# A change to a kernel

A Trainium2 kernel in raw Bass. Each change is traced through the code before it is run; then its result is given, and at the end why.

## The inputs

From the reference program:

~~~python
kernel_name = 'mk_decoder_preln_d1_seqx_r8_1fa57f'
~~~

The reference program's inputs, by name, type and shape:

~~~text
x: float32 [8, 128, 512]
ctx_4096: float32 [8, 128, 512]
mask_BxSxS2_bk0: bool [8, 128, 128]
L0_attn_freqs_cos: float32 [1, 64]
L0_attn_freqs_sin: float32 [1, 64]
L0_attn_wq: float32 [4096, 512]
L0_attn_wk: float32 [1024, 512]
L0_attn_wv: float32 [1024, 512]
L0_attn_wo: float32 [512, 4096]
L0_attn_k_cache: float32 [128, 32, 8, 128]
L0_attn_v_cache: float32 [128, 32, 8, 128]
L0_attn_block_idx: int32 [16]
L0_xattn_position_bias: float32 [32, 128, 128]
L0_xattn_ln_weight: float32 [512]
L0_xattn_w_q: float32 [4096, 512]
L0_xattn_w_k: float32 [4096, 512]
L0_xattn_w_v: float32 [4096, 512]
L0_xattn_w_out: float32 [512, 4096]
L0_ffn_W1: float32 [512, 2048]
L0_ffn_b1: float32 [2048]
L0_ffn_W2: float32 [2048, 512]
L0_ffn_b2: float32 [512]
~~~

## The kernel

This version passes the check below. Parts that the changes do not touch are left out, as marked.

~~~python
from contextlib import ExitStack
import concourse.bass as bass
from concourse import mybir
F32 = mybir.dt.float32
F32R = mybir.dt.float32r
U8 = mybir.dt.uint8
I32 = mybir.dt.int32
ALU = mybir.AluOpType
ACT = mybir.ActivationFunctionType
AX_X = mybir.AxisListType.X
P = 128
B, D = 8, 512
C = D // P
TOK = B * P
HALF = TOK // 2
# ... lines 16 to 22 left out
FF = 4 * D
NF = FF // P
UNITS = 2 * NH
NG = NF // 2
HALF_S = [0, 1, 2, 3, 4, 6, 8, 10]
LATE_S = [5, 7, 9, 11, 12, 13, 14, 15]
# ... lines 29 to 32 left out
def decoder_layer(nc, x, ctxT, mask, fcos, fsin, wq, wk, wv, wo, kc, vc, bidx,
                  xbias, lnw, xwq, xwk, xwv, xwo, w1, b1, w2, b2, out):
    with ExitStack() as ctx:
# ... lines 36 to 39 left out
        def sem(name):
            return ctx.enter_context(nc.semaphore(name))
        xacc = sb(ctx, "xacc", [P, B, D])
        xT_hi, xT_lo = pair(ctx, "xT", [P, C, TOK])
        ident = sb(ctx, "ident", [P, P])
        stats = sb(ctx, "stats", [P, B, 6])
# ... lines 46 to 80 left out
        with ExitStack() as ph:
# ... lines 82 to 92 left out
            xwo_hi, xwo_lo = pair(ph, "xwo", [P, 2, D])
            anykey = sb(ph, "anykey", [P, B])
# ... lines 95 to 98 left out
            with ExitStack() as pro:
                xn2 = sb(pro, "xn2", [P, B, D])
# ... lines 101 to 106 left out
        def at(name, offset, shape, dt=F32):
            return nc.alloc_sbuf_tensor_at(name, shape, dt, offset=offset)
        def pair_at(name, offset, shape):
            size = 4
            for n in shape[1:]:
                size *= n
            return at(name + "_hi", offset, shape, F32R), at(name + "_lo", offset + size, shape, F32R)
        xB_hi, xB_lo = pair_at("xB", 32896, [P, 4, 2, HALF])
        xS_hi, xS_lo = pair_at("xS", 66848, [P, 3, 2, HALF])
        we_raw = at("we_raw", 91424, [P, 2, C, P])
        we_hi, we_lo = pair_at("we", 95520, [P, 3, C, P])
        w2_hi, w2_lo = pair_at("w2", 107808, [P, 2, D])
# ... lines 119 to 125 stand in the diff
        hid = at("hid", 193824, [P, 2, HALF])
        hid_hi, hid_lo = pair_at("hidden", 197920, [P, 2, HALF])
# ... lines 128 to 134 stand in the diff
        hid1_lo = at("hid1_lo", 167200, [P, 2, NF, P], F32R)
        finite = at("finite", 187680, [P, 2, D], I32)
        ysum = at("ysum", 191776, [P, 2, D])
        bank = ctx.enter_context(nc.psum_tensor("bank", [P, 8, 512], F32))
        s_x = [sem(f"x_then_w2again_in{b}") for b in range(B)]
        s_rope_in, s_idx_in = sem("rope_in"), sem("idx_in")
        s_kcache, s_vcache = sem("kcache_in"), sem("vcache_in")
        s_kvraw = [sem(f"kvraw_in{i}") for i in range(2)]
        s_ident = sem("ident_made")
        s_dve, s_pool = sem("dve_chain"), sem("pool_chain")
        L = {}
        for p in (1, 2, 3):
            for e in ("stat", "sqrt", "xn", "tr", "hi", "lo"):
                L[p, e] = sem(f"ln{p}_{e}")
        s_rope = sem("rope_made")
        s_kvhi, s_kvlo, s_kvmm, s_knew, s_ktr, s_kvev = (sem(n) for n in (
            "kv_hi_made", "kv_lo_made", "kv_product", "knew_roped", "knew_transposed", "kv_evacuated"))
        s_wqraw = [sem(f"wqraw_in{i}") for i in range(2)]
        s_woraw = [sem(f"woraw_in{i}") for i in range(2)]
        s_xl, s_factor = sem("centred_weighted"), sem("factors_made")
        a_rot1, c_r1, c_s1 = sem("a_rot_products"), sem("c_reciprocal"), sem("c_score_hi")
        a = {n: sem("a_" + n) for n in (
            "Khi", "Klo", "Vhi", "Vlo", "rot", "wqhi", "wqlo", "wohi", "wolo", "S", "max", "exp", "tr",
            "pThi", "pTlo", "pv", "oThi", "oTlo", "q", "qhi", "qlo", "rinv", "wo", "y")}
        s_ctx, s_mask, s_lnw = [sem(f"ctx_in{i}") for i in range(2)], sem("mask_in"), sem("lnw_in")
        s_xb = sem("residual_and_bias")
        s_chi, s_clo, s_neg, s_any = sem("ctx_hi_made"), sem("ctx_lo_made"), sem("negmask_made"), sem("anykey_made")
        s_xraw = {n: [sem(f"x{n}raw_in{i}") for i in range(2)] for n in ("q", "k", "o", "bias")}
        s_xvraw = sem("xvraw_in")
        LAST1 = 4 * UNITS
        c = {n: sem("c_" + n) for n in (
            "qwhi", "qwlo", "kwhi", "kwlo", "vwhi", "vwlo", "owhi", "owlo", "comb", "S", "score", "max", "exp",
# ... lines 167 to 173 stand in the diff
                   "p1": "wqhi", "u2": "wqlo", "u4": "wohi", "c12": "wolo", "c22": "rot",
                   "c11": "wo", "u3": "y", "c21": "Khi", "g12": "Klo", "g22": "Vhi", "hid": "Vlo",
                   "S0": "S", "S": "max", "T": "exp", "xf": "tr", "Thi": "pThi", "Tlo": "pTlo"}
        a_total = {"q": UNITS, "qhi": UNITS, "qlo": UNITS, "rinv": UNITS, "oThi": UNITS, "oTlo": UNITS, "pv": UNITS,
                   "wqhi": NH, "wqlo": NH, "wohi": NH, "wolo": NH, "rot": NH,
                   "Khi": NH // 2, "Klo": NH // 2, "Vhi": NH // 2, "Vlo": NH // 2, "S": LAST1, "wo": LAST1, "y": LAST1, "max": LAST1, "exp": LAST1,
                   "tr": KT * UNITS, "pThi": KT * UNITS, "pTlo": KT * UNITS}
        f = {n: sem("f_" + n) for n in (
            "wehi", "welo", "wlhi", "wllo", "w2hi", "w2lo",
            "hhi", "hlo", "y0", "ahi", "alo", "alo2", "g1hi", "g1lo", "y1", "sum", "finite", "fin")}
        f0 = {n: 0 for n in f}
        for n, was in f_after.items():
            f[n], f0[n] = a[was], a_total[was]
        s_out = sem("out_written")
# ... lines 188 to 195 left out
        E_bank = [bank[:, i, :] for i in range(2)]
# ... lines 197 to 201 left out
        def p4_bank(g):
            return L_bank if g < NG - 1 else E_bank[0]
# ... lines 204 to 209 left out
        def _(sp):
# ... lines 211 to 213 left out
            for b in range(4):
                sp.dma_start(xacc[:, b, :], x[b]).then_inc(s_x[b], 16)
            for h in range(2):
                sp.dma_start(wq_raw[:, h], wq[h]).then_inc(s_wqraw[h], 16)
            for b in range(4, B):
                sp.dma_start(xacc[:, b, :], x[b]).then_inc(s_x[b], 16)
# ... lines 220 to 258 left out
            for ch in range(C):
# ... lines 260 to 262 left out
                elif ch >= 2:
                    sp.wait_ge(s_clo, ch - 1)
                sp.dma_start(c_raw[:, ch % 2, :], ctxT[:, ch, :]).then_inc(s_ctx[ch % 2], 16)
            sp.wait_ge(a["S"], LAST1)
# ... lines 267 to 270 left out
            for h in range(2):
                sp.dma_start(bias_sb[:, h], xbias[h]).then_inc(s_xraw["bias"][h], 16)
            sp.dma_start(xwk_raw[:, 1], xwk[1]).then_inc(s_xraw["k"][1], 16)
            sp.dma_start(xwq_raw[:, 1], xwq[1]).then_inc(s_xraw["q"][1], 16)
            sp.wait_ge(a["wo"], LAST1)
# ... lines 276 to 280 left out
            def c_load(it, u):
# ... lines 282 to 285 left out
                if not static or h + 2 < NH:
# ... lines 287 to 293 left out
                    sp.dma_start(bias_sb[:, hp], xbias[bass.ds(h + 2, 1)].rearrange("a p n -> (a p) n"))\
                      .then_inc(s_xraw["bias"][hp], 16)
# ... lines 296 to 308 left out
            def early(g):
                if g >= 2:
                    sp.wait_ge(f["wehi"], f0["wehi"] + g - 1)
                    sp.wait_ge(f["welo"], f0["welo"] + g - 1)
                sp.dma_start(we_raw[:, g % 2], w1[2 * g]).then_inc(s_weraw[g % 2], 16)
            def second(s_):
                if s_ >= 2:
                    sp.wait_ge(f["w2hi"], f0["w2hi"] + s_ - 1)
# ... lines 317 to 335 stand in the diff
            second(1)
            for n in range(NF):
                sp.dma_start(b1_sb[:, n:n + 1], b1[n]).then_inc(s_b1, 16)
# ... lines 339 to 344 stand in the diff
            second(3)
# ... lines 346 to 362 stand in the diff
                sp.dma_start(out[b], xacc[:, b, :]).then_inc(s_out, 16)
            sp.wait_ge(s_out, 16 * B)
        @block.gpsimd
        def _(pool):
            g = nc.gpsimd
            chain = [0]
            def link(ins):
                chain[0] += 1
                ins.then_inc(s_pool, 1)
                pool.wait_ge(s_pool, chain[0])
            link(g.memset(ident[:, :], 0.0))
# ... lines 374 to 389 left out
            def split_wq(h, hp, loads, first=False):
                rotate(None if first else h, hp, loads).then_inc(a_rot1, 1)
                pool.wait_ge(a_rot1, h + 1)
                g.tensor_tensor(wq_rot[:, :, :], wq_cos[:, :, :], wq_sin[:, :, :], ALU.add).then_inc(a["rot"], 1)
                pool.wait_ge(a["wqhi"], h + 1)
                pool.wait_ge(a["rot"], h + 1)
                g.tensor_tensor(wq_lo[:, hp], wq_rot[:, :, :], wq_hi[:, hp], ALU.subtract).then_inc(a["wqlo"], 1)
            def split_lo(dst, raw, hi, hi_sem, h, lo_sem):
                pool.wait_ge(hi_sem, h + 1)
                g.tensor_tensor(dst, raw, hi, ALU.subtract).then_inc(lo_sem, 1)
# ... lines 400 to 403 left out
            def a_step(it, u):
# ... lines 405 to 409 left out
                if isinstance(h, int) and UNITS - 6 <= it * 8 + u < UNITS - 2:
                    ch = it * 8 + u - (UNITS - 6)
# ... lines 412 to 423 left out
            g.tensor_scalar(negmask[:, :, :], mask_sb[:, :, :], -NEG, NEG, ALU.mult, ALU.add).then_inc(s_neg, 1)
            def bias_mask(n, half, hp, loads):
                pool.wait_ge(s_xraw["bias"][hp], loads)
                g.tensor_tensor(comb[:, half], bias_sb[:, hp].unsqueeze(1).to_broadcast([P, 4, P]),
                                negmask[:, 4 * half:4 * half + 4, :], ALU.add).then_inc(c["comb"], 1)
            pool.wait_ge(s_neg, 1)
            pool.wait_ge(a["wo"], LAST1)
# ... lines 431 to 453 left out
            def early_lo(g):
                pool.wait_ge(f["wehi"], f0["wehi"] + g + 1)
                g_ = g % 3
                nc.gpsimd.tensor_tensor(we_lo[:, g_], we_raw[:, g % 2], we_hi[:, g_], ALU.subtract)\
                  .then_inc(f["welo"], 1)
            def second_lo(s_):
                pool.wait_ge(f["w2hi"], f0["w2hi"] + s_ + 1)
# ... lines 461 to 479 stand in the diff
            early_lo(2)
# ... lines 481 to 507 stand in the diff
            s = nc.scalar
            def copy(dst, src):
                return s.activation(dst, src, ACT.Copy)
            def ln_sqrt(p, cnt):
                tiles = slice(4 * ((cnt - 1) // (2 if p == 2 else 1)), 4 * ((cnt - 1) // (2 if p == 2 else 1)) + 4)
                act.wait_ge(L[p, "stat"], cnt)
                s.activation(nrm[:, 1, tiles], nrm[:, 0, tiles], ACT.Sqrt).then_inc(L[p, "sqrt"], 1)
            def ln_hi(p, half):
                for b in range(4 * half, 4 * half + 4):
                    act.wait_ge(L[p, "tr"], b + 1)
                    copy(xT_hi[:, :, b * P:(b + 1) * P],
                         bank[:, ln_bank(p, b), :].rearrange("p (c n) -> p c n", c=C)).then_inc(L[p, "hi"], 1)
            def ln_scale(half):
                for b in range(4 * half, 4 * half + 4):
                    act.wait_ge(s_xl, b + 1)
                    act.wait_ge(s_factor, half + 1)
                    s.activation(xn2[:, b, :], xn2[:, b, :], ACT.Copy, scale=nrm[:, 6, b:b + 1])\
                     .then_inc(L[2, "xn"], 1)
            def kv_split(m):
# ... lines 527 to 529 left out
                copy(kv_stage[m % 2][0][:, :, :], kv_raw[:, m % 2]).then_inc(s_kvhi, 1)
# ... lines 531 to 540 left out
            def wq_split(h, hp):
                act.wait_ge(a["rot"], h + 1)
                copy(wq_hi[:, hp], wq_rot[:, :, :]).then_inc(a["wqhi"], 1)
            def raw_split(hi, raw, in_sem, loads, out_sem):
                act.wait_ge(in_sem, loads)
                copy(hi, raw).then_inc(out_sem, 1)
            def kv_group(grp, slot):
                act.wait_ge(s_kcache, 16 * TOPK)
                act.wait_ge(s_vcache, 16 * TOPK)
                copy(K_hi[:, slot].rearrange("p (b t) -> p b t", t=BLOCK), K_all[:, :, grp, :]).then_inc(a["Khi"], 1)
                copy(V_hi[:, slot], V_all[:, :, bass.ds(grp * P, P)] if not isinstance(grp, int)
                     else V_all[:, :, grp * P:(grp + 1) * P]).then_inc(a["Vhi"], 1)
            def exps(n, slot, i):
                act.wait_ge(a["max"], 4 * n + i + 1)
                s.activation(prob[:, slot, i, :].rearrange("p (a t) -> p a t", a=2), S_bank[i % 2], ACT.Exp,
                             bias=negmax[:, slot, i:i + 1], scale=1.0,
                             accum_out=rowsum[:, slot, i:i + 1]).then_inc(a["exp"], 1)
            def q_evac(n, k, cnt):
                act.wait_ge(a["q"], cnt)
                copy(q_hi[:, k], M_bank).then_inc(a["qhi"], 1)
# ... lines 561 to 580 left out
            def a_step(it, u):
# ... lines 582 to 611 left out
                if static and UNITS - 6 <= n < UNITS - 2:
                    ch = n - (UNITS - 6)
# ... lines 614 to 629 left out
            def c_exps(n, slot):
                for i in range(4):
                    act.wait_ge(c["max"], n + 1)
                    s.activation(xprob[:, slot, i, :], xscore[:, slot, i, :], ACT.Exp,
                                 bias=negmax[:, slot, i:i + 1], scale=1.0,
# ... lines 635 to 644 left out
            def early_hi(g):
                if g >= 3:
                    act.wait_ge(f["P2"], f0["P2"] + g - 2)
                raw_split(we_hi[:, g % 3], we_raw[:, g % 2], s_weraw[g % 2], 16 * (g // 2 + 1), f["wehi"])
            def second_hi(s_):
                if s_ >= 2:
                    act.wait_ge(f["y0"], f0["y0"] + s_ - 1)
                raw_split(w2_hi[:, s_ % 2], w2_raw[:, s_ % 2], s_w2raw[s_ % 2], 16 * (s_ // 2 + 1), f["w2hi"])
# ... lines 653 to 671 left out
            def c_step(it, u):
# ... lines 673 to 677 left out
                copy(xpT[:, :, 0, :], XT_bank.rearrange("p (t n) -> p t n", t=4)).then_inc(c["pThi"], 1)
# ... lines 679 to 687 left out
                if more2:
                    act.wait_ge(c["q"], n + 3)
                    copy(xq_hi[:, k], XQ_bank).then_inc(c["qhi"], 1)
# ... lines 691 to 693 left out
                copy(xo[:, 0], XO_bank[:, :, 0:P]).then_inc(c["ohi"], 1)
                act.wait_ge(c["osum"], n + 1)
                copy(xoT_hi[:, k].rearrange("p (t n) -> p t n", t=4), xo[:, 1]).then_inc(c["oThi"], 1)
# ... lines 697 to 707 left out
                if static and n == UNITS - 2:
                    early_hi(0)
                    early_hi(1)
                    second_hi(0)
                if static and n == UNITS - 1:
                    early_hi(2)
                    second_hi(1)
            c_step(0, 0)
            with act.Fori(0, 14) as it:
                for u in range(1, 5):
                    c_step(it, u)
            for u in range(1, 8):
                c_step(14, u)
            def late_hi(g):
# ... lines 722 to 728 stand in the diff
                src = bank[:, ln_bank(3, b), :]
                copy(xB_hi[:, 0:2, :, cols], src.rearrange("p (k c n) -> p k c n", k=2, c=2)).then_inc(L[3, "hi"], 1)
                copy(xf[:, 0, :, cols], src.rearrange("p (c n) -> p c n", c=C)).then_inc(f["xf"], 1)
            def x_second(b):
                act.wait_ge(L[3, "tr"], b + 1)
                cols = slice((b - 4) * P, (b - 3) * P)
                src = bank[:, ln_bank(3, b), :].rearrange("p (c n) -> p c n", c=C)
                copy(xB_hi[:, 2, :, cols], src[:, 2:4, :]).then_inc(L[3, "hi"], 1)
                copy(xf[:, 1, :, cols], src).then_inc(f["xf"], 1)
            def t_hi(n, dst, src):
                act.wait_ge(f["T"], f0["T"] + n)
                copy(dst, src).then_inc(f["Thi"], 1)
            def p1_copy(g):
                act.wait_ge(f["P1"], f0["P1"] + g + 1)
                if g >= 5:
                    act.wait_ge(f["u4"], f0["u4"] + g - 4)
                    act.wait_ge(f["u3"], f0["u3"] + g - 4)
                copy(part[:, g % 5], E_bank[0]).then_inc(f["p1"], 1)
            def hidden_first(s_, unit, src):
                s.activation(hid[:, s_ % 2], src, ACT.Gelu_apprx_tanh, bias=b1_sb[:, unit:unit + 1],
                             scale=1.0).then_inc(f["hid"], 1)
                act.wait_ge(f["hid"], f0["hid"] + s_ + 1)
                if s_ >= 2:
                    act.wait_ge(f["y0"], f0["y0"] + s_ - 1)
                copy(hid_hi[:, s_ % 2], hid[:, s_ % 2]).then_inc(f["hhi"], 1)
            def hidden_early(g):
                act.wait_ge(f["c11"], f0["c11"] + g + 1)
# ... lines 756 to 764 stand in the diff
                             scale=1.0).then_inc(f[gone], 1)
            ln_sqrt(3, 1)
            for b in range(4):
# ... lines 768 to 813 stand in the diff
                copy(hid1_hi[:, t_ % 2, 4 * q:4 * q + 4], hid1[:, 4 * q:4 * q + 4, t_ * P:(t_ + 1) * P])\
                    .then_inc(f["g1hi"], 1)
            act.wait_ge(f["wllo"], f0["wllo"] + NG)
            act.wait_ge(f["g22"], f0["g22"] + NG)
            for q in range(4):
                for n in range(4 * q, 4 * q + 4):
# ... lines 820 to 826 left out
        def _(dve):
            v = nc.vector
            chain = [0]
            def link(ins):
                chain[0] += 1
                ins.then_inc(s_dve, 1)
                dve.wait_ge(s_dve, chain[0])
            def newton(p, cnt, sl, dst):
                dve.wait_ge(L[p, "sqrt"], cnt)
                link(v.reciprocal(nrm[:, 2, sl], nrm[:, 1, sl]))
                link(v.tensor_tensor(nrm[:, 3, sl], nrm[:, 2, sl], nrm[:, 2, sl], ALU.mult))
                link(v.tensor_tensor(nrm[:, 4, sl], nrm[:, 3, sl], nrm[:, 0, sl], ALU.mult))
                link(v.tensor_scalar(nrm[:, 3, sl], nrm[:, 4, sl], -0.5, 1.5, ALU.mult, ALU.add))
                link(v.tensor_tensor(nrm[:, dst, sl], nrm[:, 2, sl], nrm[:, 3, sl], ALU.mult))
            def ln_stats(half):
                for b in range(4 * half, 4 * half + 4):
                    last = v.bn_stats(stats[:, b, :], xacc[:, b, :])
                link(last)
            def layernorm(p, xn, half, meanwhile=None):
                sl = slice(4 * half, 4 * half + 4)
                cnt = (2 if p == 2 else 1) * half
                for b in range(4 * half, 4 * half + 4):
                    last = v.bn_aggr(meanvar[:, b, :], stats[:, b, :])
                link(last)
                v.tensor_scalar(nrm[:, 0, sl], meanvar[:, sl, 1], EPS, None, ALU.add).then_inc(L[p, "stat"], 1)
                if p == 2:
                    for b in range(4 * half, 4 * half + 4):
                        v.scalar_tensor_tensor(xn[:, b, :], xacc[:, b, :], meanvar[:, b, 0:1], lnw_sb[:, :],
                                               ALU.subtract, ALU.mult).then_inc(s_xl, 1)
                if meanwhile:
                    meanwhile()
                newton(p, cnt + 1, sl, 5)
                if p == 2:
                    link(v.tensor_tensor(nrm[:, 6, sl], nrm[:, 5, sl], nrm[:, 5, sl], ALU.mult))
                    link(v.tensor_tensor(nrm[:, 6, sl], nrm[:, 6, sl], meanvar[:, sl, 1], ALU.mult))
                    v.tensor_scalar(nrm[:, 0, sl], nrm[:, 6, sl], EPS, None, ALU.add).then_inc(L[p, "stat"], 1)
                    newton(p, cnt + 2, sl, 7)
                    v.tensor_scalar(nrm[:, 8, sl], nrm[:, 5, sl], 1.0, None, ALU.add)
                    v.scalar_tensor_tensor(nrm[:, 9, sl], meanvar[:, sl, 0], -1.0, nrm[:, 5, sl],
                                           ALU.mult, ALU.mult)
                    v.tensor_tensor(nrm[:, 6, sl], nrm[:, 5, sl], nrm[:, 7, sl], ALU.mult).then_inc(s_factor, 1)
                else:
                    for b in range(4 * half, 4 * half + 4):
                        v.tensor_scalar(xn[:, b, :], xacc[:, b, :], meanvar[:, b, 0:1],
                                        nrm[:, 5, b:b + 1], ALU.subtract, ALU.mult).then_inc(L[p, "xn"], 1)
# ... lines 872 to 1015 left out
            def c_step(it, u):
# ... lines 1017 to 1024 left out
                v.tensor_tensor(xpT[:, :, 1, :], XT_bank.rearrange("p (t n) -> p t n", t=4), xpT[:, :, 0, :],
                                ALU.subtract).then_inc(c["pTlo"], 1)
# ... lines 1027 to 1040 left out
                if more2:
                    dve.wait_ge(c["qhi"], n + 3)
                    v.tensor_tensor(xq_lo[:, k], XQ_bank, xq_hi[:, k], ALU.subtract).then_inc(c["qlo"], 1)
# ... lines 1044 to 1050 left out
                v.tensor_tensor(xo[:, 1], XO_bank[:, :, P:2 * P], xo[:, 0], ALU.add)\
# ... lines 1052 to 1055 left out
                v.tensor_tensor(xoT_lo[:, k].rearrange("p (t n) -> p t n", t=4), xo[:, 1],
                                xoT_hi[:, k].rearrange("p (t n) -> p t n", t=4),
                                ALU.subtract).then_inc(c["oTlo"], 1)
# ... lines 1059 to 1064 left out
            dve.wait_ge(c["res"], B)
# ... lines 1066 to 1068 left out
            for u in range(1, 8):
                c_step(14, u)
            dve.wait_ge(c["rinv"], UNITS)
            dve.wait_ge(c["y"], LAST1 - 4)
            ln_stats(0)
            def last_outputs():
                for i in range(4):
# ... lines 1076 to 1091 stand in the diff
                 .then_inc(f["hlo"], 1)
            def x_second_lo(b):
                dve.wait_ge(L[3, "hi"], b + 1)
                dve.wait_ge(f["xf"], f0["xf"] + b + 1)
                cols = slice((b - 4) * P, (b - 3) * P)
                v.tensor_tensor(xB_lo[:, 2, :, cols], xf[:, 1, 2:4, cols],
                                xB_hi[:, 2, :, cols], ALU.subtract).then_inc(L[3, "lo"], 1)
            def t_lo(n, dst, src, hi):
                dve.wait_ge(f["Thi"], f0["Thi"] + n)
                v.tensor_tensor(dst, src, hi, ALU.subtract).then_inc(f["Tlo"], 1)
            def c11(g):
                dve.wait_ge(f["P2"], f0["P2"] + g + 1)
# ... lines 1104 to 1131 stand in the diff
                v.tensor_tensor(part[:, g % 5], p6_bank(g), part[:, g % 5], ALU.add).then_inc(f["u2"], 1)
# ... lines 1133 to 1140 stand in the diff
                dve.wait_ge(f["u2"], f0["u2"] + g + 1)
                if g:
                    dve.wait_ge(f["g12"], f0["g12"] + g)
                v.tensor_tensor(late[:, 1], Z_bank, part[:, g % 5], ALU.add).then_inc(f["u4"], 1)
            def c22(g):
                dve.wait_ge(f["u3"], f0["u3"] + g + 1)
                if g:
                    dve.wait_ge(f["g22"], f0["g22"] + g)
                v.tensor_tensor(late[:, 2], Z_bank, late[:, 0], ALU.add).then_inc(f["c22"], 1)
            def c12(g):
                dve.wait_ge(f["P3"], f0["P3"] + g + 1)
                dve.wait_ge(f["u4"], f0["u4"] + g + 1)
# ... lines 1153 to 1160 stand in the diff
                u3(g)
                c22(g)
                if g + 4 < NG:
                    c11(g + 4)
                    h_lo(HALF_S[g + 4])
                c12(g)
                c21(g)
# ... lines 1168 to 1181 stand in the diff
                cols = slice(t_ * P, (t_ + 1) * P)
                v.tensor_tensor(hid1_lo[:, t_ % 2, 4 * q:4 * q + 4], hid1[:, 4 * q:4 * q + 4, cols],
                                hid1_hi[:, t_ % 2, 4 * q:4 * q + 4], ALU.subtract).then_inc(f["g1lo"], 1)
            def finish(b, y):
                if b >= 2:
                    dve.wait_ge(f["fin"], f0["fin"] + b - 1)
                v.tensor_scalar(finite[:, b % 2], y, 0.0, 0.0, ALU.mult, ALU.is_equal).then_inc(f["finite"], 1)
                if b == 0:
                    dve.wait_ge(s_xb, B)
                v.tensor_tensor(ysum[:, b % 2], y, xacc[:, b, :], ALU.add).then_inc(f["sum"], 1)
                dve.wait_ge(f["finite"], f0["finite"] + b + 1)
                dve.wait_ge(f["sum"], f0["sum"] + b + 1)
                v.copy_predicated(xacc[:, b, :], finite[:, b % 2], ysum[:, b % 2]).then_inc(f["fin"], 1)
# ... lines 1195 to 1201 left out
            dve.wait_ge(f["y0"], f0["y0"] + NF)
# ... lines 1203 to 1216 left out
        def _(pe):
# ... lines 1218 to 1228 left out
            def ln_transpose(p, xn, half):
                for b in range(4 * half, 4 * half + 4):
                    pe.wait_ge(L[p, "xn"], b + 1)
                    if p < 3 and b >= 4:
                        pe.wait_ge(L[p, "lo"], b - 3)
# ... lines 1234 to 1265 left out
            def scores(n, k, ks, i):
                cols = slice(i * P, (i + 1) * P)
# ... lines 1268 to 1365 left out
            def c_scores(n, k):
                pe.wait_ge(c["qlo"], n + 1)
                pe.wait_ge(c["klo"], n + 1)
                for i in range(4):
                    cols = slice(i * P, (i + 1) * P)
# ... lines 1371 to 1491 left out
            def p1(g):
                pe.wait_ge(f["welo"], f0["welo"] + g + 1)
                if g:
                    pe.wait_ge(f["p1"], f0["p1"] + g)
                product(E_bank[0], early_w(g, 0), xb(0)).then_inc(f["P1"], 1)
            def p2(g):
                if g:
                    pe.wait_ge(f["c11"], f0["c11"] + g)
                product(E_bank[1], early_w(g, 1), xb(1)).then_inc(f["P2"], 1)
            def p6(g):
                pe.wait_ge(f["wllo"], f0["wllo"] + g + 1)
                if g == 0:
                    pe.wait_ge(f["Tlo"], f0["Tlo"] + 4)
                elif g < 4:
                    pe.wait_ge(f["c21"], f0["c21"] + g)
                elif g == 4:
                    pe.wait_ge(f["p1"], f0["p1"] + NG)
                elif g == 5:
                    pe.wait_ge(f["c11"], f0["c11"] + NG)
# ... lines 1511 to 1513 left out
            def p5(g):
                if g:
                    pe.wait_ge(f["c12"], f0["c12"] + g)
                product(Z_bank, late_w(g, 1), xb(3)).then_inc(f["P5"], 1)
            def p7(g):
                if g < 4:
                    pe.wait_ge(f["u2"], f0["u2"] + g + 1)
                else:
                    pe.wait_ge(f["c21"], f0["c21"] + g)
                product(L_bank, late_w(g, 3), xs(1)).then_inc(f["P7"], 1)
            def p3(g):
                if g < NG - 1:
                    pe.wait_ge(f["c22"], f0["c22"] + g + 1)
                else:
                    pe.wait_ge(f["u3"], f0["u3"] + NG)
                product(p3_bank(g), late_w(g, 4), xb(2)).then_inc(f["P3"], 1)
            def p4(g):
                if g < NG - 1:
                    pe.wait_ge(f["u3"], f0["u3"] + g + 1)
                else:
                    pe.wait_ge(f["u2"], f0["u2"] + g)
                product(p4_bank(g), late_w(g, 0), xs(2)).then_inc(f["P4"], 1)
            def y0(s_, tiles):
                if 0 in tiles:
                    pe.wait_ge(f["hlo"], f0["hlo"] + s_ + 1)
                    pe.wait_ge(f["w2lo"], f0["w2lo"] + s_ + 1)
                for i in tiles:
                    last = mm3(Y_bank[i], [z[:, s_ % 2, i * P:(i + 1) * P] for z in (hid_hi, hid_lo)],
                               [z[:, s_ % 2, :] for z in (w2_hi, w2_lo)], s_ == 0, s_ == NF - 1)
# ... lines 1543 to 1564 stand in the diff
            for g in range(4):
                fill = 3 if g == 0 else LATE_S[g - 1]
                p6(g)
                y0(fill, FIRST)
                p5(g)
                p1(g + 4)
                p7(g)
                p2(g + 4)
                p3(g)
                y0(fill, LAST)
                p4(g)
                y0(HALF_S[g + 4], EVERY)
# ... lines 1577 to 1592 stand in the diff
            pe.wait_ge(f["u2"], f0["u2"] + NG)
            pe.wait_ge(f["c12"], f0["c12"] + NG)
            pe.wait_ge(f["c21"], f0["c21"] + NG)
            for t_ in range(4):
                for n in range(NF):
                    if n % 4 == 0:
                        pe.wait_ge(f["g1lo"], f0["g1lo"] + 4 * t_ + n // 4 + 1)
                    if t_ == 0:
                        if n % 3 == 2:
                            pe.wait_ge(f["alo2"], f0["alo2"] + n // 3 + 1)
                        else:
                            pe.wait_ge(f["alo"], f0["alo"] + n - n // 3 + 1)
                    last = mm3(Y1_bank[t_], [z[:, t_ % 2, n, :] for z in (hid1_hi, hid1_lo)],
                               [z[:, n, :] for z in (w2all_hi, w2all_lo)], n == 0, n == NF - 1)
                last.then_inc(f["y1"], 1)
def layouts(i):
# ... lines 1609 to 1612 left out
    def four_heads(w):
        return w.reshape(2, D, C, P).transpose(0, 3, 2, 1)
# ... lines 1615 to 1654 left out
~~~

## The check

Each version is built for the chip and then run in the instruction-level simulator with its race detector on. The run must end, and the outputs must be finite and agree with the reference within bounds. A version can fail by a data race, a semaphore race, a deadlock, NaN or inf, wrong values, a read of memory that it has not written, or a refusal by the build. The simulator fills memory that was never written with NaN and refuses most reads of bytes that still belong to an earlier tile.

## Change 1, to the kernel above

~~~diff
--- before.py
+++ after.py
@@ -119,7 +119,7 @@
         xn3 = at("xn3", 116000, [P, B, D])
         xf = at("xf", 132384, [P, 2, C, HALF])
         hid1 = at("hid1", 116000, [P, NF, HALF])
-        wl_f = at("wl_f", 148768, [P, 8, 2, P])
+        wl_f = [at("wl_f0", 148768, [P, 8, 2, P]), at("wl_f1", 214304, [P, 8, 2, P])]
         wl_hi, wl_lo = pair_at("wl", 156960, [P, 2, 5, 2, P])
         part = at("part", 177440, [P, 5, HALF])
         late = at("late", 187680, [P, 3, HALF])
@@ -128,7 +128,7 @@
         w2_raw = at("w2_raw", 224608, [P, 2, D])
         b1_sb = at("b1_sb", 228704, [P, NF])
         b2_sb = at("b2_sb", 222560, [P, D])
-        w2_again = at("w2_again", 206112, [P, 8, D])
+        w2_again = at("w2_again", 206112, [P, 4, D])
         w2all_hi = at("w2all_hi", 32896, [P, NF, D], F32R)
         w2all_lo = at("w2all_lo", 66848, [P, NF, D], F32R)
         hid1_hi = at("hid1_hi", 148768, [P, 2, NF, P], F32R)
@@ -167,7 +167,7 @@
             "tr", "pThi", "pTlo", "pv", "ohi", "osum", "oThi", "oTlo", "q", "qhi", "qlo", "k", "khi", "klo", "v", "vhi", "vlo",
             "rinv", "wo", "y", "res")}
         s_weraw = [sem(f"weraw_in{i}") for i in range(2)]
-        s_wlraw = sem("wlraw_in")
+        s_wlraw = [sem(f"wlraw_in{i}") for i in range(2)]
         s_w2raw = [sem(f"w2raw_in{i}") for i in range(2)]
         s_b, s_b1 = sem("b2_in"), sem("b1_in")
         f_after = {"P1": "q", "P2": "qhi", "P3": "qlo", "P4": "rinv", "P5": "oThi", "P6": "oTlo", "P7": "pv",
@@ -317,19 +317,19 @@
                     sp.wait_ge(f["w2lo"], f0["w2lo"] + s_ - 1)
                 sp.dma_start(w2_raw[:, s_ % 2], w2[Y_ORDER[s_]]).then_inc(s_w2raw[s_ % 2], 16)
             def late_weights(g):
-                if g:
-                    sp.wait_ge(f["wlhi"], f0["wlhi"] + g)
-                    sp.wait_ge(f["wllo"], f0["wllo"] + g)
-                sp.dma_start(wl_f[:, 0:4].rearrange("p (a s) c n -> p a (s c) n", a=2),
-                             w1[2 * g:2 * g + 2].rearrange("a p c n -> p a c n")).then_inc(s_wlraw, 16)
+                if g >= 2:
+                    sp.wait_ge(f["wlhi"], f0["wlhi"] + g - 1)
+                    sp.wait_ge(f["wllo"], f0["wllo"] + g - 1)
+                sp.dma_start(wl_f[g % 2][:, 0:4].rearrange("p (a s) c n -> p a (s c) n", a=2),
+                             w1[2 * g:2 * g + 2].rearrange("a p c n -> p a c n")).then_inc(s_wlraw[g % 2], 16)
             def again(n):
-                if n >= 8:
-                    sp.wait_ge(f["ahi"], f0["ahi"] + n - 7)
-                    if (n - 8) % 3 == 2:
-                        sp.wait_ge(f["alo2"], f0["alo2"] + (n - 8) // 3 + 1)
+                if n >= 4:
+                    sp.wait_ge(f["ahi"], f0["ahi"] + n - 3)
+                    if (n - 4) % 3 == 2:
+                        sp.wait_ge(f["alo2"], f0["alo2"] + (n - 4) // 3 + 1)
                     else:
-                        sp.wait_ge(f["alo"], f0["alo"] + n - 8 - (n - 8) // 3 + 1)
-                sp.dma_start(w2_again[:, n % 8], w2[n]).then_inc(s_x[n % 8], 16)
+                        sp.wait_ge(f["alo"], f0["alo"] + n - 4 - (n - 4) // 3 + 1)
+                sp.dma_start(w2_again[:, n % 4], w2[n]).then_inc(s_x[n % 4], 16)
             early(0)
             early(1)
             second(0)
@@ -339,6 +339,7 @@
             early(2)
             sp.wait_ge(c["wo"], LAST1)
             late_weights(0)
+            late_weights(1)
             sp.dma_start(b2_sb[:, :], b2.partition_broadcast(P)).then_inc(s_b, 16)
             early(3)
             second(2)
@@ -346,17 +347,17 @@
             early(4)
             second(4)
             for g in range(NG):
-                if g + 1 < NG:
-                    late_weights(g + 1)
+                if g + 2 < NG:
+                    late_weights(g + 2)
                 if g + 5 < NG:
                     early(g + 5)
-                if g < 2:
-                    for n in range(4 * g, 4 * g + 4):
+                if g == 0:
+                    for n in range(4):
                         again(n)
                 for s_ in (5 + 2 * g, 6 + 2 * g) if g < 3 else (8 + g,):
                     if s_ < NF:
                         second(s_)
-            for n in range(8, NF):
+            for n in range(4, NF):
                 again(n)
             for b in range(B):
                 sp.wait_ge(f["fin"], f0["fin"] + b + 1)
@@ -461,19 +462,20 @@
                 g.tensor_tensor(w2_lo[:, s_ % 2], w2_raw[:, s_ % 2], w2_hi[:, s_ % 2], ALU.subtract)\
                  .then_inc(f["w2lo"], 1)
             def late_sums(n):
-                pool.wait_ge(s_wlraw, 16 * (n + 1))
-                if n:
-                    pool.wait_ge(f["wlhi"], f0["wlhi"] + n)
-                    pool.wait_ge(f["wllo"], f0["wllo"] + n)
-                g.tensor_tensor(wl_f[:, 4], wl_f[:, 2], wl_f[:, 3], ALU.add).then_inc(f["S0"], 1)
-                g.tensor_tensor(wl_f[:, 6], wl_f[:, 0], wl_f[:, 2], ALU.subtract)
+                w = wl_f[n % 2]
+                pool.wait_ge(s_wlraw[n % 2], 16 * (n // 2 + 1))
+                if n >= 2:
+                    pool.wait_ge(f["wlhi"], f0["wlhi"] + n - 1)
+                    pool.wait_ge(f["wllo"], f0["wllo"] + n - 1)
+                g.tensor_tensor(w[:, 4], w[:, 2], w[:, 3], ALU.add).then_inc(f["S0"], 1)
+                g.tensor_tensor(w[:, 6], w[:, 0], w[:, 2], ALU.subtract)
                 pool.wait_ge(f["S0"], f0["S0"] + 2 * n + 1)
-                g.tensor_tensor(wl_f[:, 5], wl_f[:, 4], wl_f[:, 0], ALU.subtract).then_inc(f["S0"], 1)
+                g.tensor_tensor(w[:, 5], w[:, 4], w[:, 0], ALU.subtract).then_inc(f["S0"], 1)
                 pool.wait_ge(f["S0"], f0["S0"] + 2 * n + 2)
-                g.tensor_tensor(wl_f[:, 7], wl_f[:, 1], wl_f[:, 5], ALU.subtract).then_inc(f["S"], 1)
+                g.tensor_tensor(w[:, 7], w[:, 1], w[:, 5], ALU.subtract).then_inc(f["S"], 1)
             def late_lo(n):
                 pool.wait_ge(f["wlhi"], f0["wlhi"] + n + 1)
-                g.tensor_tensor(wl_lo[:, n % 2], wl_f[:, 3:8], wl_hi[:, n % 2], ALU.subtract).then_inc(f["wllo"], 1)
+                g.tensor_tensor(wl_lo[:, n % 2], wl_f[n % 2][:, 3:8], wl_hi[:, n % 2], ALU.subtract).then_inc(f["wllo"], 1)
             early_lo(0)
             early_lo(1)
             second_lo(0)
@@ -481,27 +483,32 @@
             second_lo(1)
             pool.wait_ge(c["wo"], LAST1)
             late_sums(0)
-            late_lo(0)
+            late_sums(1)
+            pool.wait_ge(s_b, 16)
+            def bias(b):
+                g.tensor_tensor(xacc[:, b, :], xacc[:, b, :], b2_sb[:, :], ALU.add).then_inc(s_xb, 1)
             early_lo(3)
             second_lo(2)
+            early_lo(4)
+            late_lo(0)
             second_lo(3)
-            early_lo(4)
-            pool.wait_ge(s_b, 16)
+            pool.wait_ge(L[3, "xn"], B)
             for n in range(NG):
-                if n + 1 < NG:
-                    late_sums(n + 1)
-                    late_lo(n + 1)
                 if n + 4 < NG:
                     second_lo(HALF_S[n + 4])
                 if n + 5 < NG:
                     early_lo(n + 5)
+                if n + 1 < NG:
+                    late_lo(n + 1)
+                if n + 2 < NG:
+                    late_sums(n + 2)
                 second_lo(LATE_S[n])
-                if n == 0:
-                    pool.wait_ge(L[3, "xn"], B)
-                g.tensor_tensor(xacc[:, n, :], xacc[:, n, :], b2_sb[:, :], ALU.add).then_inc(s_xb, 1)
+                if n < 4:
+                    bias(2 * n)
+                    bias(2 * n + 1)
             for n in range(2, NF, 3):
                 pool.wait_ge(f["ahi"], f0["ahi"] + n + 1)
-                g.tensor_tensor(w2all_lo[:, n], w2_again[:, n % 8], w2all_hi[:, n], ALU.subtract)\
+                g.tensor_tensor(w2all_lo[:, n], w2_again[:, n % 4], w2all_hi[:, n], ALU.subtract)\
                  .then_inc(f["alo2"], 1)
         @block.scalar
         def _(act):
@@ -722,7 +729,7 @@
                 act.wait_ge(f["S"], f0["S"] + g + 1)
                 if g >= 2:
                     act.wait_ge(f["P4"], f0["P4"] + g - 1)
-                copy(wl_hi[:, g % 2], wl_f[:, 3:8]).then_inc(f["wlhi"], 1)
+                copy(wl_hi[:, g % 2], wl_f[g % 2][:, 3:8]).then_inc(f["wlhi"], 1)
             def x_first(b):
                 act.wait_ge(L[3, "tr"], b + 1)
                 cols = slice(b * P, (b + 1) * P)
@@ -756,9 +763,7 @@
                 hidden_first(HALF_S[g], 2 * g, hid[:, HALF_S[g] % 2])
             def hidden_late(g):
                 act.wait_ge(f["c21"], f0["c21"] + g + 1)
-                if LATE_S[g] >= 2:
-                    act.wait_ge(f["hlo"], f0["hlo"] + LATE_S[g] - 1)
-                hidden_first(LATE_S[g], 2 * g + 1, late[:, 0])
+                hidden_first(LATE_S[g], 2 * g + 1, hid[:, LATE_S[g] % 2])
             def hidden_second(g, made, gone, unit, src):
                 act.wait_ge(f[made], f0[made] + g + 1)
                 s.activation(hid1[:, unit], src, ACT.Gelu_apprx_tanh, bias=b1_sb[:, unit:unit + 1],
@@ -768,46 +773,50 @@
                 x_first(b)
             ln_sqrt(3, 2)
             p1_copy(0)
+            early_hi(3)
             p1_copy(1)
             act.wait_ge(s_b1, 16 * NF)
-            hidden_early(0)
-            early_hi(3)
             x_second(4)
             x_second(5)
+            hidden_early(0)
             hidden_early(1)
-            p1_copy(2)
+            early_hi(4)
             x_second(6)
             x_second(7)
+            p1_copy(2)
+            second_hi(2)
+            t_hi(1, xB_hi[:, 3], xf[:, 0, 0:2])
+            hidden_early(2)
             late_hi(0)
-            t_hi(1, xB_hi[:, 3], xf[:, 0, 0:2])
-            second_hi(2)
+            p1_copy(3)
             t_hi(2, xS_hi[:, 0], xf[:, 1, 2:4])
             t_hi(3, xS_hi[:, 1], xf[:, 1, 0:2])
-            p1_copy(3)
+            second_hi(3)
             t_hi(4, xS_hi[:, 2], xf[:, 0, 2:4])
-            hidden_early(2)
-            early_hi(4)
-            second_hi(3)
             hidden_early(3)
             for g in range(NG):
-                if g + 1 < NG:
-                    late_hi(g + 1)
                 if g + 4 < NG:
                     second_hi(HALF_S[g + 4])
                     p1_copy(g + 4)
+                if g + 1 < NG:
+                    late_hi(g + 1)
+                if g + 1 == NG:
+                    second_hi(LATE_S[g])
+                    hidden_late(g)
                 hidden_second(g, "c22", "g22", 2 * g + 1, late[:, 2])
                 if g + 4 < NG:
                     hidden_early(g + 4)
                 if g + 5 < NG:
                     early_hi(g + 5)
                 hidden_second(g, "c12", "g12", 2 * g, late[:, 1])
-                second_hi(LATE_S[g])
-                hidden_late(g)
+                if g + 1 < NG:
+                    second_hi(LATE_S[g])
+                    hidden_late(g)
             def again_hi(n):
-                act.wait_ge(s_x[n % 8], 16 * (n // 8 + 2))
+                act.wait_ge(s_x[n % 4], 16 * (n // 4 + 2))
                 if n == 0:
                     act.wait_ge(f["P4"], f0["P4"] + NG)
-                copy(w2all_hi[:, n], w2_again[:, n % 8]).then_inc(f["ahi"], 1)
+                copy(w2all_hi[:, n], w2_again[:, n % 4]).then_inc(f["ahi"], 1)
             def hid1_split(t_, q):
                 if t_ >= 2:
                     act.wait_ge(f["y1"], f0["y1"] + t_ - 1)
@@ -1076,16 +1085,18 @@
                     accumulate(c, UNITS - 1, 1, 1, i, bank[:, 4 + i, :], None)
             layernorm(3, xn3, 0, meanwhile=last_outputs)
             dve.wait_ge(c["y"], LAST1)
-            ln_stats(1)
-            def x_first_lo():
-                for b in range(4):
-                    dve.wait_ge(L[3, "hi"], b + 1)
-                    dve.wait_ge(f["xf"], f0["xf"] + b + 1)
-                    cols = slice(b * P, (b + 1) * P)
-                    v.tensor_tensor(xB_lo[:, 0:2, :, cols],
-                                    xf[:, 0, :, cols].rearrange("p (k c) n -> p k c n", k=2),
-                                    xB_hi[:, 0:2, :, cols], ALU.subtract).then_inc(L[3, "lo"], 1)
-            layernorm(3, xn3, 1, meanwhile=x_first_lo)
+            def x_first_lo(b):
+                dve.wait_ge(L[3, "hi"], b + 1)
+                dve.wait_ge(f["xf"], f0["xf"] + b + 1)
+                cols = slice(b * P, (b + 1) * P)
+                v.tensor_tensor(xB_lo[:, 0:2, :, cols],
+                                xf[:, 0, :, cols].rearrange("p (k c) n -> p k c n", k=2),
+                                xB_hi[:, 0:2, :, cols], ALU.subtract).then_inc(L[3, "lo"], 1)
+            for b in range(4):
+                last = v.bn_stats(stats[:, 4 + b, :], xacc[:, 4 + b, :])
+                x_first_lo(b)
+            link(last)
+            layernorm(3, xn3, 1)
             def h_lo(s_):
                 dve.wait_ge(f["hhi"], f0["hhi"] + s_ + 1)
                 v.tensor_tensor(hid_lo[:, s_ % 2], hid[:, s_ % 2], hid_hi[:, s_ % 2], ALU.subtract)\
@@ -1104,28 +1115,28 @@
                 dve.wait_ge(f["p1"], f0["p1"] + g + 1)
                 v.tensor_tensor(hid[:, HALF_S[g] % 2], E_bank[1], part[:, g % 5], ALU.add).then_inc(f["c11"], 1)
             c11(0)
+            c11(1)
             x_second_lo(4)
             x_second_lo(5)
             h_lo(0)
-            c11(1)
             x_second_lo(6)
             x_second_lo(7)
+            h_lo(1)
             dve.wait_ge(f["xf"], f0["xf"] + B)
             v.tensor_tensor(xf[:, 0, 0:2], xf[:, 1, 0:2], xf[:, 0, 0:2], ALU.subtract).then_inc(f["T"], 1)
+            c11(2)
             dve.wait_ge(f["T"], f0["T"] + 1)
             link(v.tensor_tensor(xf[:, 1, 0:2], xf[:, 1, 2:4], xf[:, 1, 0:2], ALU.subtract))
             v.tensor_tensor(xf[:, 1, 2:4], xf[:, 1, 2:4], xf[:, 0, 0:2], ALU.subtract).then_inc(f["T"], 2)
+            h_lo(2)
             dve.wait_ge(f["T"], f0["T"] + 3)
             v.tensor_tensor(xf[:, 0, 2:4], xf[:, 0, 2:4], xf[:, 1, 2:4], ALU.subtract).then_inc(f["T"], 1)
+            t_lo(2, xS_lo[:, 0], xf[:, 1, 2:4], xS_hi[:, 0])
+            c11(3)
             t_lo(1, xB_lo[:, 3], xf[:, 0, 0:2], xB_hi[:, 3])
-            h_lo(1)
-            c11(2)
-            t_lo(2, xS_lo[:, 0], xf[:, 1, 2:4], xS_hi[:, 0])
             t_lo(3, xS_lo[:, 1], xf[:, 1, 0:2], xS_hi[:, 1])
+            h_lo(3)
             t_lo(4, xS_lo[:, 2], xf[:, 0, 2:4], xS_hi[:, 2])
-            h_lo(2)
-            c11(3)
-            h_lo(3)
             def u2(g):
                 dve.wait_ge(f["P6"], f0["P6"] + g + 1)
                 dve.wait_ge(f["p1"], f0["p1"] + g + 1)
@@ -1133,8 +1144,6 @@
             def u3(g):
                 dve.wait_ge(f["P7"], f0["P7"] + g + 1)
                 dve.wait_ge(f["u2"], f0["u2"] + g + 1)
-                if g:
-                    dve.wait_ge(f["hid"], f0["hid"] + LATE_S[g - 1] + 1)
                 v.tensor_tensor(late[:, 0], L_bank, part[:, g % 5], ALU.add).then_inc(f["u3"], 1)
             def u4(g):
                 dve.wait_ge(f["P5"], f0["P5"] + g + 1)
@@ -1153,8 +1162,8 @@
                 v.tensor_tensor(late[:, 1], p3_bank(g), late[:, 1], ALU.add).then_inc(f["c12"], 1)
             def c21(g):
                 dve.wait_ge(f["P4"], f0["P4"] + g + 1)
-                dve.wait_ge(f["c22"], f0["c22"] + g + 1)
-                v.tensor_tensor(late[:, 0], p4_bank(g), late[:, 0], ALU.add).then_inc(f["c21"], 1)
+                dve.wait_ge(f["u3"], f0["u3"] + g + 1)
+                v.tensor_tensor(hid[:, LATE_S[g] % 2], p4_bank(g), late[:, 0], ALU.add).then_inc(f["c21"], 1)
             for g in range(NG - 1):
                 u2(g)
                 u4(g)
@@ -1168,14 +1177,14 @@
                 h_lo(LATE_S[g])
             u2(NG - 1)
             u3(NG - 1)
+            c21(NG - 1)
             u4(NG - 1)
             c22(NG - 1)
-            c21(NG - 1)
+            h_lo(LATE_S[NG - 1])
             c12(NG - 1)
-            h_lo(LATE_S[NG - 1])
             def again_lo(n):
                 dve.wait_ge(f["ahi"], f0["ahi"] + n + 1)
-                v.tensor_tensor(w2all_lo[:, n], w2_again[:, n % 8], w2all_hi[:, n], ALU.subtract)\
+                v.tensor_tensor(w2all_lo[:, n], w2_again[:, n % 4], w2all_hi[:, n], ALU.subtract)\
                  .then_inc(f["alo"], 1)
             def hid1_lo_split(t_, q):
                 dve.wait_ge(f["g1hi"], f0["g1hi"] + 4 * t_ + q + 1)
@@ -1543,22 +1552,33 @@
                 if 3 in tiles:
                     last.then_inc(f["y0"], 1)
             FIRST, LAST, EVERY = (0, 1), (2, 3), (0, 1, 2, 3)
-            pe.wait_ge(L[3, "lo"], 4)
-            pe.wait_ge(f["xf"], f0["xf"] + 4)
-            pe.wait_ge(c["y"], LAST1)
-            p1(0)
-            p2(0)
+            def first_products():
+                pe.wait_ge(c["y"], LAST1)
+                pe.wait_ge(f["welo"], f0["welo"] + 1)
+                pe.wait_ge(L[3, "hi"], 4)
+                pe.wait_ge(f["xf"], f0["xf"] + 4)
+                for k in range(2):
+                    for ch in range(2):
+                        t.matmul(E_bank[k], we_hi[:, 0, 2 * k + ch, :], xB_hi[:, k, ch, :], start=ch == 0, stop=False)
+                        t.matmul(E_bank[k], we_lo[:, 0, 2 * k + ch, :], xB_hi[:, k, ch, :], start=False, stop=False)
+                pe.wait_ge(L[3, "lo"], 4)
+                for k in range(2):
+                    for ch in range(2):
+                        last = t.matmul(E_bank[k], we_hi[:, 0, 2 * k + ch, :], xB_lo[:, k, ch, :],
+                                        start=False, stop=ch == 1)
+                    last.then_inc(f["P1"] if k == 0 else f["P2"], 1)
+            first_products()
             p1(1)
+            p2(1)
             transpose_second(4)
             transpose_second(5)
-            p2(1)
             p1(2)
+            y0(0, EVERY)
             transpose_second(6)
             transpose_second(7)
-            y0(0, EVERY)
             p2(2)
+            y0(1, EVERY)
             p1(3)
-            y0(1, EVERY)
             p2(3)
             y0(2, EVERY)
             pe.wait_ge(L[3, "lo"], B)
@@ -1577,16 +1597,16 @@
             p6(4)
             for g in range(4, NG - 1):
                 p5(g)
-                y0(LATE_S[g - 1], FIRST)
                 p7(g)
                 p6(g + 1)
+                y0(LATE_S[g - 1], FIRST)
                 p3(g)
                 y0(LATE_S[g - 1], LAST)
                 p4(g)
             p7(NG - 1)
+            p5(NG - 1)
+            p4(NG - 1)
             y0(LATE_S[NG - 2], FIRST)
-            p4(NG - 1)
-            p5(NG - 1)
             p3(NG - 1)
             y0(LATE_S[NG - 2], LAST)
             y0(NF - 1, EVERY)
~~~

### Trace

1. Hunks in order.
 - `wl_f` becomes two buffers, at 148768 and 214304; `w2_again` shrinks to 4 slots; `s_wlraw` becomes two semaphores.
 - SP: `late_weights` runs two ahead, and `again` uses modulus 4 on `s_x[0..3]`.
 - Pool: `late_sums` and `late_lo` select a buffer and are reordered; bias adds go in pairs for n<4.
 - ACT: `late_hi` selects a buffer; `hidden_late` loses an `hlo` wait and reads `hid`; the issue order changes.
 - DVE: `x_first_lo` is interleaved with `bn_stats`; `c11`, `h_lo` and `t_lo` are reordered; `u3` loses its `hid` wait; `c21` writes `hid`; the tail is reordered.
 - PE: `first_products` replaces p1(0) and p2(0); the prologue, steady order and tail change.

2. Addresses. `w2_again` is 4·512·4 = 8192 bytes, 206112 to 214304. `wl_f1` is 8·2·128·4 = 8192, 214304 to 222496. `b2_sb` starts at 222560, `w2_raw` ends at 228704 and `b1_sb` at 228768, below 229376. No named late buffer overlaps the new one.

3. Is the early write to 214304 safe? `late_weights(1)` follows `sp.wait_ge(c["wo"], LAST1)`. Earlier occupants come from left-out allocations. The operands of the attention products are finished by then. Whether a small operand of the last accumulate lies there cannot be read; no printed line shows a conflict.

4. `wl_f` turns. n=0 and n=1 load with no wait, each on its own semaphore, and Pool waits for 16. n=2 waits `wlhi`≥1 and `wllo`≥1, the readers of buffer 0, then Pool waits 32 on `s_wlraw[0]`. n=7 waits for 6 and then 64 on semaphore 1. `S0` is still 2n+1 and 2n+2, from Pool only. Two of these `wl_f` loads in flight, each waited for separately, never share a semaphore, as the Trainium skill's DMA page advises (one per in-flight slot).

5. `again`. Slots 0 to 3 hold count 16 from x. Load n=0 gives 32, and `16 * (n // 4 + 2)` = 32. n=4 waits `ahi`≥1 and `alo`≥1. n=6 has n-4=2, so `alo2`≥1. n=15 has 11, so `alo2`≥4. For m=10 the formula gives 10-3+1 = 8, matching 0,1,3,4,6,7,9,10. The counts are right.

6. Does `c21` into `hid` collide? `LATE_S` is 5,7,9,11,12..15. At g=0 it writes slot 1, last held by s=3, whose `h_lo(3)` is complete: `c21(0)` waits `P4`≥1, and PE's y0(3) waited `hlo`≥4 before p4(0); that `h_lo` had waited `hhi`, so the ACT copy is over. At g=1 s=7 goes to slot 1, after `h_lo(5)`. At g=4 s=12 goes to slot 0, after `h_lo(10)`; at g=7 s=15 follows `h_lo(13)`, each by the same chain through `P4`. ACT then waits `c21`, which carries the removed `hlo` order. Closed.

7. `late[:, 0]` after the lost `u3` wait: its readers are now only `c22` and `c21`, both DVE and both waiting `u3`. The next `u3` waits `P7`, and PE had waited the previous round's `c21`, which follows `c22` on DVE, in p6 or p7 before that increment, so both reads are complete; ACT no longer reads it. Taking `c21(7)` before `c22(7)` is harmless since `c21` no longer overwrites the operand.

8. `first_products`. It waits `y`, `welo`≥1, `hi`≥4 and `xf`≥4, so we_hi, we_lo and xB_hi are made; `lo`≥4 precedes xB_lo. Do two open groups clear each other? They are E_bank[0] and E_bank[1], and the PSUM page confines a first-matmul clear to one bank. Each has start at ch=0 and stop on the final lo term. Chunk 2k+ch pairs with `p (k c n)`. Semaphores P1 and P2 each rise once; `early_hi(3)` waits P2≥1, after every read of slot 0.

9. DVE `link(last)` now attaches to `bn_stats` of tile 7 after the `x_first_lo` calls. The count and the wait still match, and `bn_aggr` follows. `x_first_lo` needs ACT `x_first`, which needs only first-half transposes, so there is no cycle through `ln_sqrt(3, 2)`.

10. Prologue deadlock check. p1(1) needs p1_copy(0); p2(1) needs c11(0); c11(1) needs P2=2 and p1_copy(1). Transposes 4,5 feed x_second(4),(5), then hidden_early(0), h_lo(0) and y0(0). Only then do transposes 6,7 run; ACT before x_second(6) needs c11(1) and P2≥2, both earlier. y0(1) needs h_lo(1), after x_second_lo(7): available. second_hi(2) needs y0≥1. c11(2) needs P2=3 and p1_copy(2). t_lo(2) needs p1_copy(3), whose p1(3) follows y0(1). h_lo(3) needs hidden_early(3), which needs T=4, already issued. It drains.

11. Does y0(0) before transposes 6,7 share banks with them? `ln_bank` is left out. In the earlier order y0(0) waited only on `h_lo(0)`, which did not depend on evacuation of 6 and 7; that passing order could not hold 6 or 7 in Y banks. For 4 and 5, h_lo(0) follows x_second_lo(5), which waits both evacuations. No clash follows from printed lines.

12. Steady loop. g=0: p1_copy(4) waits p1(4), reached after p6(0) (`wllo`≥1, `Tlo`≥4) and y0(3); Pool has done late_lo(0) and second_lo(3) before its loop. p6(1) needs late_lo(1), behind early_lo(5); early_hi(5) needs only c11(4). Middle g=4: p6(5) needs `wllo`≥6; ACT late_hi(5) follows hidden_late(3), needing `y0`≥10, and y0(10) already ran. late_sums(5) ran at n=3. g=6: p6(7) needs late_hi(7) with P4≥6 and second_hi(13) with `y0`≥12: satisfied.

13. Tail. p7(7) waits c21≥7, p5(7) c12≥7, p4(7) u2≥7, which frees E_bank[0]. DVE c21(7) feeds hidden_late(7), whose `y0`≥14 was met by y0(13) at g=6. h_lo(15) follows c22(7), and p3(7) needs only u3≥8. No circle.

14. `again_hi(0)` waits P4≥8, but p3(7) now runs later and reads xB, under `w2all_hi`. ACT has by then passed hidden_second(7) on `c12`, and c12(7) waits P3=8 and u4, hence P5. Closed. `hid1_hi` over the wl buffers follows the same point.

15. Bias: `L[3, "xn"]`≥8 precedes every xacc update, `s_b` precedes b2 reads, and n=0..3 give eight increments for `s_xb`≥B.

16. Forecast: a pass. The riskiest access is the early DMA into 214304, covered by `sp.wait_ge(c["wo"], LAST1)` as far as is printed; next is w2all_hi over xB, closed by the `c12` wait.

Verdict before the run: it passes the check (chance of passing: 84 in 100).

### Result

The version passed the check. It also gave the right result on a Trainium2 chip.

## Why change 1 passed

A near version failed with a semaphore race:

~~~text
SemaphoreRace: Pool (I-975) waits for semaphore $229 wlraw_in >= 16, which can be met by SP (I-560) (incremented it to 16) and also by SP (I-561) (incremented it to 32): on hardware the wait may pass after either.
~~~

From that version to this one:

~~~diff
--- before.py
+++ after.py
@@ -168,5 +168,5 @@
             "rinv", "wo", "y", "res")}
         s_weraw = [sem(f"weraw_in{i}") for i in range(2)]
-        s_wlraw = sem("wlraw_in")
+        s_wlraw = [sem(f"wlraw_in{i}") for i in range(2)]
         s_w2raw = [sem(f"w2raw_in{i}") for i in range(2)]
         s_b, s_b1 = sem("b2_in"), sem("b1_in")
@@ -322,5 +322,5 @@
                     sp.wait_ge(f["wllo"], f0["wllo"] + g - 1)
                 sp.dma_start(wl_f[g % 2][:, 0:4].rearrange("p (a s) c n -> p a (s c) n", a=2),
-                             w1[2 * g:2 * g + 2].rearrange("a p c n -> p a c n")).then_inc(s_wlraw, 16)
+                             w1[2 * g:2 * g + 2].rearrange("a p c n -> p a c n")).then_inc(s_wlraw[g % 2], 16)
             def again(n):
                 if n >= 4:
@@ -464,5 +464,5 @@
             def late_sums(n):
                 w = wl_f[n % 2]
-                pool.wait_ge(s_wlraw, 16 * (n + 1))
+                pool.wait_ge(s_wlraw[n % 2], 16 * (n // 2 + 1))
                 if n >= 2:
                     pool.wait_ge(f["wlhi"], f0["wlhi"] + n - 1)
~~~

The easiest place to break is the pair of loads `late_weights(0)` and `late_weights(1)`, which SP now issues back to back with no wait between them. Pool must know that load 0 has landed before `late_sums(0)` reads `wl_f[0]`. This version gives each buffer its own count: `.then_inc(s_wlraw[g % 2], 16)` against `pool.wait_ge(s_wlraw[n % 2], 16 * (n // 2 + 1))`.

Load 2 reuses semaphore 0 only after `wlhi` and `wllo` reach 1. Those follow Pool's wait on load 0, so one load at most is in flight per semaphore.

The near version kept one `s_wlraw` and waited for `16 * (n + 1)`. Its message names exactly this: the Pool wait for `wlraw_in >= 16` can be met by SP I-560 or by I-561. These are loads 0 and 1: only `late_weights` raises `s_wlraw`, by 16 each time, so the raises to 16 and to 32 are its first two. The kernel before the change also had one semaphore, but `if g:` made load 1 wait for `wlhi` and `wllo` of load 0.

The deciding rule is in the message and in the Trainium skill's DMA page: two DMAs in flight that share a semaphore can fill a threshold below their total with increments of both, so each in-flight slot that is waited for separately needs its own.

The trace in hindsight. The forecast was right. Step 4 decided it, and its counts recompute: 16 for the first loads, 32 for load 2, 64 for load 7.

Step 12, "early_hi(5) needs only c11(4)", is false: it also waits `P2`≥3 and its load, and on ACT it stands behind `hidden_second(0, ...)`, which waits `c22`≥1.

Step 11, "y0(0) waited only on `h_lo(0)`", is false: `y0` also waits `w2lo`≥1.

Step 14, "p3(7) now runs later", is false as a change: p3(7) already followed p4(7) before the change. What is new between them is `y0(LATE_S[NG - 2], FIRST)` in place of p5(7).

Steps 3 and 11 rested on left-out allocations and `ln_bank`, and step 13 on the unprinted `p6_bank` for what `u2` frees. The pass settles those doubts for the simulator, and the chip run gave the right result.

To carry over. When a change lets two DMA loads into a double buffer be in flight together and each is waited for separately, check that each buffer has its own completion semaphore, that the wait value counts only that buffer's loads, and that its next load waits for the readers of the last.
